# A change to a kernel

A Trainium2 kernel in Tile for eight cores. Each change is traced through the code before it is run; then its result is given, and at the end why.

## The reference

~~~python
import numpy as np
import jax
import jax.numpy as jnp
def _softmax(x, axis=-1):
    return jax.nn.softmax(x, axis=axis)
def _gelu(x):
    return jax.nn.gelu(x, approximate=True)
def _silu(x):
    return jax.nn.silu(x)
def _sigmoid(x):
    return jax.nn.sigmoid(x)
def _layernorm(x, axis=-1, eps=1e-05):
    m = jnp.mean(x, axis=axis, keepdims=True)
    v = jnp.var(x, axis=axis, keepdims=True)
    return (x - m) / jnp.sqrt(v + eps)
def _scatter_add(tgt, idx, src, axis=0):
    return tgt.at[idx].add(src)
def _segment_sum(src, seg, n):
    return jax.ops.segment_sum(src, seg, n)
kernel_name = 'mk_adj_preln_d1_adj_r2_1bc152'
def setup_float32(seed: int=0):
    np.random.seed(seed)
    _w = jnp.asarray
    def _rec_inputs():
        import jax
        import jax.numpy as jnp
        _gk = jax.random.key(0)
        x = -0.0002928 + 1 * jax.random.normal(jax.random.fold_in(_gk, 1), (4096, 256), jnp.float32)
        _w = (1.0 + jnp.arange(4096, dtype=jnp.float32)) ** (-0.5)
        _w = _w / _w.mean()
        _pij = jnp.clip(0.00195312 * _w[:, None] * _w[None, :], 0.0, 1.0)
        _a = jax.random.uniform(jax.random.fold_in(_gk, 2), (4096, 4096)) < _pij
        _a = jnp.logical_or(_a, jnp.swapaxes(_a, -1, -2))
        _a = jnp.logical_or(_a, jnp.eye(4096, dtype=bool))
        _af = _a.astype(jnp.float32)
        _af = _af * jax.random.uniform(jax.random.fold_in(_gk, 3), (4096, 4096), jnp.float32, 0.05, 5.41998)
        adj = _af
        return (x, adj)
    x, adj = _rec_inputs()
    def _L0_gnn_setup():
        import jax, jax.numpy as jnp
        import numpy as np
        N = 4096
        D = 256
        key = jax.random.key(0)
        ks = jax.random.split(key, 6)
        s = 1.0 / np.sqrt(D)
        return {'x': jax.random.normal(ks[0], (N, D), jnp.float32), 'spatial_encoding': jax.random.normal(ks[1], (N, N), jnp.float32), 'edge_encoding': jax.random.normal(ks[2], (N, N), jnp.float32), 'Wq': jax.random.normal(ks[3], (D, D), jnp.float32) * s, 'bq': jnp.zeros((D,), jnp.float32), 'Wk': jax.random.normal(ks[4], (D, D), jnp.float32) * s, 'bk': jnp.zeros((D,), jnp.float32), 'Wv': jax.random.normal(ks[5], (D, D), jnp.float32) * s, 'bv': jnp.zeros((D,), jnp.float32)}
    _L0_gnn_all = _L0_gnn_setup()
    _L0_gnn_in = {k: v for k, v in _L0_gnn_all.items() if k in ('Wq', 'bq', 'Wk', 'bk', 'Wv', 'bv')}
    del _L0_gnn_all
    return {'x': x, 'adj': adj, 'L0_gnn_Wq': _L0_gnn_in['Wq'], 'L0_gnn_bq': _L0_gnn_in['bq'], 'L0_gnn_Wk': _L0_gnn_in['Wk'], 'L0_gnn_bk': _L0_gnn_in['bk'], 'L0_gnn_Wv': _L0_gnn_in['Wv'], 'L0_gnn_bv': _L0_gnn_in['bv']}
def reference_float32(x, adj, L0_gnn_Wq, L0_gnn_bq, L0_gnn_Wk, L0_gnn_bk, L0_gnn_Wv, L0_gnn_bv):
    import jax
    import jax.numpy as jnp
    def _L0_gnn_ref(x, spatial_encoding, edge_encoding, Wq, bq, Wk, bk, Wv, bv):
        import jax, jax.numpy as jnp
        import numpy as np
        N = 4096
        D = 256
        q = x @ Wq.T + bq
        k = x @ Wk.T + bk
        v = x @ Wv.T + bv
        scale = 1.0 / jnp.sqrt(jnp.asarray(q.shape[-1], q.dtype))
        a = q @ k.T * scale + spatial_encoding + edge_encoding
        attn = jax.nn.softmax(a, axis=-1)
        return attn @ v
    h = jnp.maximum(_layernorm(x, axis=-1), 0.0)
    x = x + _L0_gnn_ref(h, adj, adj, L0_gnn_Wq, L0_gnn_bq, L0_gnn_Wk, L0_gnn_bk, L0_gnn_Wv, L0_gnn_bv)
    return x
_drawn_inputs = setup_float32
def setup_float32(seed=0):
    import zlib
    import numpy as np
    out = dict(_drawn_inputs(seed))
    spreads = {'L0_gnn_bq': (0.0, 0.71), 'L0_gnn_bk': (0.0, 0.8), 'L0_gnn_bv': (0.0, 0.1)}
    factors = {}
    for name, (base, spread) in spreads.items():
        noise = np.random.default_rng([zlib.crc32(name.encode()), seed]).standard_normal(out[name].shape)
        drawn = base * np.exp(spread * noise) if base else spread * noise
        out[name] = jnp.asarray(drawn.astype(out[name].dtype))
    for name, factor in factors.items():
        out[name] = (out[name] * factor).astype(out[name].dtype)
    return out
def setup_inputs():
    return {k: jnp.asarray(v).astype(jnp.bfloat16) for k, v in setup_float32(0).items()}
def reference(**inputs):
    out = reference_float32(**{k: v.astype(jnp.float32) for k, v in inputs.items()})
    return jax.tree.map(lambda v: v.astype(jnp.bfloat16), out)
~~~

## The kernel

This version passes the check below.

~~~python
import concourse.bass as bass
from concourse import mybir
from concourse.masks import make_identity
F32 = mybir.dt.float32
BF16 = mybir.dt.bfloat16
U32 = mybir.dt.uint32
ALU = mybir.AluOpType
ACTF = mybir.ActivationFunctionType
AX = mybir.AxisListType
ENG = mybir.EngineType
GROUPS = [list(range(8))]
def input_shard_spec():
    return {}
def kernel(tc, ins, outs):
    nc = tc.nc
    x, adj = ins["x"], ins["adj"]
    Wq, bq, Wk = ins["L0_gnn_Wq"], ins["L0_gnn_bq"], ins["L0_gnn_Wk"]
    Wv, bv = ins["L0_gnn_Wv"], ins["L0_gnn_bv"]
    out = outs[0]
    pid_sp = nc.sync.partition_id()
    def after(one, other):
        tc.add_manual_dep(
            one.ins, other.ins.name,
            mybir.DependencyInfo(mybir.DependencyClass.Sync, mybir.DependencyReason.DATA), reason="dma order",
        )
    with (
        tc.tile_pool(name="const", bufs=1) as cp,
        tc.tile_pool(name="work", bufs=3) as wp,
        tc.tile_pool(name="psS", bufs=3, space=bass.MemoryType.PSUM) as psS,
        tc.tile_pool(name="psO", bufs=1, space=bass.MemoryType.PSUM) as psO,
        tc.tile_pool(name="psM", bufs=1, space=bass.MemoryType.PSUM) as psM,
        tc.manual_schedule(engines={ENG.PE, ENG.Activation, ENG.DVE, ENG.SP}),
    ):
        def big(name):
            return psS.tile([128, 1024], F32, name=name, tag="s")
        def small(name, shape=(128, 4), dt=F32):
            return psM.tile(list(shape), dt, name=name, tag="m")
        wq_sb = cp.tile([128, 2, 256], BF16, name="wq_sb")
        wk_sb = cp.tile([128, 2, 256], BF16, name="wk_sb")
        nc.scalar.dma_start(out=wq_sb[:], in_=Wq[:, :].rearrange("(h p) d -> p h d", p=128))
        nc.scalar.dma_start(out=wk_sb[:], in_=Wk[:, :].rearrange("(h p) d -> p h d", p=128))
        pid_act = nc.scalar.partition_id()
        xq = cp.tile([128, 2, 2, 256], BF16, name="xq")
        xv = x[:, :].rearrange("(a r b i p) d -> b a i r (p d)", a=4, r=8, b=2, i=32, p=2)
        for b in range(2):
            eng, pid = (nc.sync, pid_sp) if b == 0 else (nc.scalar, pid_act)
            eng.dma_start(
                out=xq[:, b].rearrange("q p d -> q (p d)"),
                in_=xv[b][:, :, bass.ds(pid, 1), :].rearrange("a i r e -> a i (r e)"),
            )
        adj_sb = [cp.tile([128, 4, 1024], BF16, name=f"adj{m}") for m in range(4)]
        av = adj[:, :].rearrange("(m r t j) (a k) -> m t a j r k", m=4, r=8, t=4, j=32, a=4)
        def load_adj(m, t, eng=nc.sync, pid=pid_sp):
            return eng.dma_start(
                out=adj_sb[m][:, t, :],
                in_=av[m, t][:, :, bass.ds(pid, 1), :].rearrange("a j r k -> a j (r k)"),
            )
        wv_sb = cp.tile([128, 2, 256], BF16, name="wv_sb")
        brow = cp.tile([1, 256], BF16, name="brow")
        bvb = cp.tile([128, 256], BF16, name="bvb")
        bvb3 = cp.tile([128, 128], BF16, name="bvb3")
        for t in range(3):
            load_adj(0, t)
        nc.gpsimd.dma_start(out=wv_sb[:], in_=Wv[:, :].rearrange("(h p) d -> p h d", p=128))
        nc.gpsimd.dma_start(out=brow[:], in_=bq[:].rearrange("(o d) -> o d", o=1))
        load_adj(0, 3, nc.gpsimd, nc.gpsimd.partition_id())
        eps = cp.tile([128, 1], F32, name="eps")
        nc.vector.memset(eps[:], 1e-5)
        ones = cp.tile([1, 8], BF16, name="ones")
        nc.vector.memset(ones[:], 1.0)
        junk = cp.tile([128, 2], F32, name="junk")
        nc.scalar.activation(out=junk[:, 0:1], in_=eps[:], func=ACTF.Abs_reciprocal_sqrt)
        zeros = cp.tile([128, 512], BF16, name="zeros")
        nc.vector.memset(zeros[:], 0.0)
        warm = psO.tile([128, 512], F32, name="warm", tag="O")
        def keep_busy(n, cols=512):
            for _ in range(n):
                nc.tensor.matmul(warm[:, 0:cols], lhsT=zeros[:, 0:128], rhs=zeros[:, 0:cols], start=True, stop=True)
        keep_busy(9)
        mr = cp.tile([128, 32], BF16, name="mr")
        nc.gpsimd.memset(mr[:], 0.0)
        ident = cp.tile([128, 128], BF16, name="ident")
        make_identity(nc, ident[:])
        m2i = cp.tile([128, 4], BF16, name="m2i")
        nc.gpsimd.tensor_scalar(out=m2i[:], in0=ident[:, 0:4], scalar1=-2.0, scalar2=None, op0=ALU.mult)
        V_own = cp.tile([128, 4, 2, 129], BF16, name="V_own")
        nc.gpsimd.memset(V_own[:, :, :, 128:129], 1.0)
        def unit(m, h):
            return 2 * max(m - 1, 0) + h
        xr = cp.tile([128, 256], BF16, name="xr")
        xr3 = cp.tile([128, 6, 128], BF16, name="xr3")
        hT_own = cp.tile([128, 2, 2, 128, 2], BF16, name="hT_own")
        sts, mvs, rss, hns = [], [], [], []
        for b in range(2):
            sts.append(wp.tile([128, 2, 6], F32, name="st", tag="st", bufs=2))
            mvs.append(wp.tile([128, 2, 2], F32, name="mv", tag="mv", bufs=2))
            rss.append(wp.tile([128, 2], F32, name="rs", tag="rs", bufs=2))
            hns.append(wp.tile([128, 2, 256], BF16, name="hn", tag="hn", bufs=2))
        def ln_stats(b, p):
            nc.vector.bn_stats(out=sts[b][:, p, :], in_=xq[:, b, p, :])
        def ln_std(b):
            for p in range(2):
                nc.vector.bn_aggr(out=mvs[b][:, p, :], in_=sts[b][:, p, :])
            nc.scalar.activation(
                out=rss[b][:], in_=mvs[b][:, :, 1], func=ACTF.Abs_reciprocal_sqrt, bias=eps[:], scale=1.0
            )
        def ln_scale(b):
            for p in range(2):
                nc.vector.tensor_scalar(
                    out=hns[b][:, p, :], in0=xq[:, b, p, :], scalar1=mvs[b][:, p, 0:1], scalar2=rss[b][:, p : p + 1],
                    op0=ALU.subtract, op1=ALU.mult,
                )
        def ln_flip(b, p):
            hps = psS.tile([128, 2, 128], BF16, name="hps", tag="s")
            for dh in range(2):
                nc.tensor.transpose(hps[:, dh, :], hns[b][:, p, 128 * dh : 128 * dh + 128], ident[:])
            return nc.scalar.activation(out=hT_own[:, b, :, :, p], in_=hps[:], func=ACTF.Relu)
        bqc = cp.tile([128, 2], BF16, name="bqc")
        bp = cp.tile([128, 2], F32, name="bp")
        ln_stats(0, 0)
        ln_stats(0, 1)
        ln_std(0)
        ln_scale(0)
        ln_stats(1, 0)
        ln_stats(1, 1)
        ln_flip(0, 0)
        ln_flip(0, 1)
        ln_std(1)
        ln_scale(1)
        A = cp.tile([128, 2, 256], BF16, name="A")
        aps = big("aps")
        for mh in range(2):
            for kh in range(2):
                nc.tensor.matmul(
                    aps[:, 256 * mh : 256 * mh + 256], lhsT=wq_sb[:, kh, 128 * mh : 128 * mh + 128],
                    rhs=wk_sb[:, kh, :], start=(kh == 0), stop=(kh == 1),
                )
        bps = small("bps")
        for h in range(2):
            nc.tensor.matmul(
                bps[:, h : h + 1], lhsT=brow[:, 128 * h : 128 * h + 128], rhs=ones[:, 0:1], start=True, stop=True
            )
        nc.scalar.copy(out=A[:].rearrange("d h e -> d (h e)"), in_=aps[:, 0:512])
        keep_busy(3)
        ln_flip(1, 0)
        last_relu = ln_flip(1, 1)
        wvT = cp.tile([128, 2, 256], BF16, name="wvT")
        wps = psS.tile([128, 2, 256], BF16, name="wps", tag="s")
        for vh in range(2):
            for dh in range(2):
                nc.tensor.transpose(
                    wps[:, dh, 128 * vh : 128 * vh + 128], wv_sb[:, vh, 128 * dh : 128 * dh + 128], ident[:]
                )
        nc.scalar.copy(out=wvT[:], in_=wps[:])
        nc.scalar.activation(out=junk[:, 1:2], in_=rss[1][:, 0:1], func=ACTF.Exp)
        nc.vector.tensor_copy(out=bqc[:], in_=bps[:, 0:2])
        bps2 = small("bps2")
        for eh in range(2):
            for kh in range(2):
                nc.tensor.matmul(
                    bps2[:, eh : eh + 1], lhsT=wk_sb[:, kh, 128 * eh : 128 * eh + 128], rhs=bqc[:, kh : kh + 1],
                    start=(kh == 0), stop=(kh == 1),
                )
        nc.vector.tensor_copy(out=bp[:], in_=bps2[:, 0:2])
        qp = cp.tile([128, 2, 2, 128, 2], BF16, name="qp")
        def q_proj(b):
            qps = big("qps")
            for eh in range(2):
                for dh in range(2):
                    nc.tensor.matmul(
                        qps[:, 256 * eh : 256 * eh + 256], lhsT=A[:, dh, 128 * eh : 128 * eh + 128],
                        rhs=hT_own[:, b, dh].rearrange("d c p -> d (c p)"), start=(dh == 0), stop=(dh == 1),
                    )
            for eh in range(2):
                nc.vector.tensor_scalar(
                    out=qp[:, eh, b].rearrange("e c p -> e (c p)"), in0=qps[:, 256 * eh : 256 * eh + 256],
                    scalar1=bp[:, eh : eh + 1], scalar2=1.0 / 32.0, op0=ALU.add, op1=ALU.mult,
                )
        q_proj(0)
        q_proj(1)
        vps = big("vps")
        for b in range(2):
            for p in range(2):
                for dh in range(2):
                    nc.tensor.matmul(
                        vps[:, 512 * b + 256 * p : 512 * b + 256 * p + 256], lhsT=hT_own[:, b, dh, :, p],
                        rhs=wvT[:, dh, :], start=(dh == 0), stop=(dh == 1),
                    )
        nc.scalar.copy(out=V_own[:, :, :, 0:128], in_=vps[:].rearrange("q (m c v) -> q m c v", m=4, c=2))
        hT = cp.tile([128, 8, 2, 2, 4, 64], BF16, name="hT")
        V = cp.tile([128, 8, 4, 2, 129], BF16, name="V")
        xb = cp.tile([128, 256], F32, name="xb")
        xb3 = cp.tile([128, 6, 128], F32, name="xb3")
        Stile, mxs, Sbs, Ps, PTs, Os = {}, {}, {}, {}, {}, {}
        mps, nps, nm = {}, {}, {}
        def open_group(m):
            if m not in mxs:
                mxs[m] = wp.tile([128, 3, 4], BF16, name="mx", tag="mx", bufs=4)
        def open_sb(m, t):
            if (m, t) not in Sbs:
                Sbs[m, t] = wp.tile([128, 1024], F32, name="sb", tag="sb", bufs=9)
        def qk_bank(m, t, S, rhs, dhs=range(2)):
            c0 = 32 * m + 16 * (t % 2)
            for dh in dhs:
                for a in range(4):
                    nc.tensor.matmul(
                        S[32 * a : 32 * a + 32, :],
                        lhsT=qp[:, dh, t // 2, c0 : c0 + 16, :].rearrange("e c p -> e (c p)"), rhs=rhs(dh, a),
                        start=(dh == 0), stop=(dh == 1), tile_position=(0, 32 * a),
                    )
        pairs = [[(2, 0)], [(3, 0)], [(0, 1), (1, 1)], [(2, 1)], [(3, 1)]]
        banks = {}
        def half_bank(t, b):
            if (t, b) not in banks:
                pair = [p for p in pairs if (t, b) in p]
                if pair:
                    S = big("S2")
                    for i, key in enumerate(pair[0]):
                        banks[key] = S[:, 512 * i : 512 * i + 512]
                elif t == 0:
                    banks[t, b] = psO.tile([128, 512], F32, name="S0", tag="O")[:]
                else:
                    banks[t, b] = small("S1", (128, 512))[:]
            return banks[t, b]
        def qk_half(m, t, b, dhs=range(2)):
            qk_bank(m, t, half_bank(t, b), lambda dh, a: hT[:, :, b, dh, a, :], dhs)
        def add_half(m, t, b):
            open_group(m)
            open_sb(m, t)
            return nc.vector.tensor_tensor_reduce(
                out=Sbs[m, t][:].rearrange("q (r b c) -> q r b c", r=8, b=2)[:, :, b, :],
                in0=banks[t, b].rearrange("q (r c) -> q r c", r=8),
                in1=adj_sb[m][:, t, :].rearrange("q (r b c) -> q r b c", r=8, b=2)[:, :, b, :],
                scale=1.0, scalar=-3.0e38, op0=ALU.add, op1=ALU.max, accum_out=mxs[m][:, 1 + b, t : t + 1],
            )
        def join_halves(m, t0, t1):
            return nc.vector.tensor_tensor(
                out=mxs[m][:, 0, t0:t1], in0=mxs[m][:, 1, t0:t1], in1=mxs[m][:, 2, t0:t1], op=ALU.max
            )
        def qk(m, t):
            Stile[m, t] = big("S")
            for h in range(2):
                qk_bank(
                    m, t, Stile[m, t][:, 512 * h : 512 * h + 512], lambda dh, a: hT[:, 4 * h : 4 * h + 4, :, dh, a, :]
                )
        def add(m, t):
            open_group(m)
            open_sb(m, t)
            nc.vector.tensor_tensor_reduce(
                out=Sbs[m, t][:], in0=Stile[m, t][:], in1=adj_sb[m][:, t, :],
                scale=1.0, scalar=-3.0e38, op0=ALU.add, op1=ALU.max, accum_out=mxs[m][:, 0, t : t + 1],
            )
        def mx_flip(m, t0, t1):
            mps[m, t0] = small("mps", (4, 128))
            nc.tensor.matmul(
                mps[m, t0][0 : t1 - t0], lhsT=mxs[m][:, 0, t0:t1], rhs=ident[:], start=True, stop=True,
                tile_position=(0, 0),
            )
        def mx_fold(m, t0, t1):
            n = t1 - t0
            nc.vector.tensor_reduce(
                out=mr[0:n], in_=mps[m, t0][0:n].rearrange("t (a j) -> t j a", a=4), axis=AX.X, op=ALU.max
            )
        def mx_back(m, t0, t1):
            n = t1 - t0
            nps[m, t0] = small("nps")
            for a in range(4):
                nc.tensor.matmul(
                    nps[m, t0][32 * a : 32 * a + 32, 0:n], lhsT=mr[:], rhs=m2i[:, 0:n],
                    start=True, stop=True, tile_position=(0, 32 * a),
                )
        def mx_out(m, t0, t1):
            nm[m] = nm.get(m) or wp.tile([128, 4], F32, name="nm", tag="nm", bufs=4)
            nc.scalar.copy(out=nm[m][:, t0:t1], in_=nps[m, t0][:, 0 : t1 - t0])
        def expo(m, t):
            Ps[m, t] = wp.tile([128, 1024], BF16, name="P", tag="P", bufs=6)
            nc.scalar.activation(
                out=Ps[m, t][:], in_=Sbs[m, t][:], func=ACTF.Exp, bias=nm[m][:, t : t + 1], scale=2.0
            )
        def flip(m, t):
            if m not in PTs:
                PTs[m] = cp.tile([128, 16, 4, 32], U32, name=f"PT{m}")
            nc.vector.transpose(
                out=PTs[m][:, :, t, :], in_=Ps[m, t][:].bitcast(U32).rearrange("q (b i) -> q b i", i=32)
            )
        def values(m, ks):
            PTb = PTs[m][:].bitcast(BF16).rearrange("k b t (j p) -> k b t j p", p=2)
            if m not in Os:
                Os[m] = psO.tile([128, 2, 129], F32, name="O", tag="O")
            for k in ks:
                b, r, p = k // 16, (k // 2) % 8, k % 2
                for t in range(4):
                    nc.tensor.matmul(
                        Os[m][32 * t : 32 * t + 32].rearrange("q c v -> q (c v)"), lhsT=PTb[:, 2 * r + b, t, :, p],
                        rhs=V[:, r, 2 * b + p].rearrange("k c v -> k (c v)"),
                        start=(k == 0), stop=(k == 31), tile_position=(0, 32 * t),
                    )
        def values_half(m, h, ks):
            PTb = PTs[m][:].bitcast(BF16).rearrange("k b t (j p) -> k b (t j) p", p=2)
            if (m, h) not in Os:
                pool, tag = (psO, "O") if m == 0 or (m, h) == (2, 0) else (psS, "s")
                Os[m, h] = pool.tile([128, 129], F32, name="Oh", tag=tag)
            for k in ks:
                b, r, p = k // 16, (k // 2) % 8, k % 2
                for c in range(2):
                    nc.tensor.matmul(
                        Os[m, h][64 * c : 64 * c + 64, :], lhsT=PTb[:, 2 * r + b, 64 * h : 64 * h + 64, p],
                        rhs=V[:, r, 2 * b + p, c, :], start=(k == 0), stop=(k == 31), tile_position=(0, 64 * c),
                    )
        every = cp.tile([128, 8, 256], BF16, name="every")
        ob = cp.tile([128, 256], BF16, name="ob")
        ri = cp.tile([128, 7], F32, name="ri")
        every3 = cp.tile([64, 6, 8, 256], BF16, name="every3")
        ob3 = cp.tile([128, 6, 128], BF16, name="ob3")
        def recip(m):
            nc.vector.reciprocal(out=ri[:, 6:7], in_=Os[m][:, 0, 128:129])
        def norm(m):
            ot = wp.tile([128, 256], F32, name="ot", tag="ot", bufs=2)
            nc.scalar.activation(
                out=ot[:].rearrange("q (c v) -> q c v", c=2), in_=Os[m][:, :, 0:128], func=ACTF.Copy, scale=ri[:, 6:7]
            )
            nc.gpsimd.tensor_tensor(out=ob[:], in0=ot[:], in1=xb[:], op=ALU.add)
        def recip_half(m, h):
            u = unit(m, h)
            nc.vector.reciprocal(out=ri[:, u : u + 1], in_=Os[m, h][:, 128:129])
        def norm_half_act(m, h):
            u = unit(m, h)
            ot = wp.tile([128, 128], F32, name="oth", tag="oth", bufs=2)
            nc.scalar.activation(out=ot[:], in_=Os[m, h][:, 0:128], func=ACTF.Copy, scale=ri[:, u : u + 1])
            nc.gpsimd.tensor_tensor(out=ob3[:, u, :], in0=ot[:], in1=xb3[:, u, :], op=ALU.add)
        def norm_half(m, h):
            u = unit(m, h)
            recip_half(m, h)
            return nc.vector.scalar_tensor_tensor(
                out=ob3[:, u, :], in0=Os[m, h][:, 0:128], scalar=ri[:, u : u + 1], in1=xb3[:, u, :],
                op0=ALU.mult, op1=ALU.add,
            )
        with tc.collective(replica_groups=GROUPS, shared_outs=[hT[:], V[:]], sems=5) as cc:
            s = cc.sems
            n, trig = [], []
            for k, (b, d0, d1) in enumerate([(0, 0, 2), (1, 0, 1), (1, 1, 2)]):
                n.append(cc.remote_dma_broadcast_einops(
                    hT[:, :, b, d0:d1].rearrange("d r h a c -> d r (h a c)"),
                    hT_own[:, b, d0:d1].rearrange("d h c p -> d (h c p)"),
                    remote_sem=s[k], repeat="R p f -> S p R f",
                ))
                trig.append(cc.last_trigger)
                cc.wait_inc(s[k], n[k], acquire=[hT[:, :, b, d0:d1]])
            for t in range(4):
                load_adj(1, t) if t else after(load_adj(1, t), last_relu)
            qk_half(0, 0, 0)
            qk_half(0, 2, 0)
            add_half(0, 0, 0)
            qk_half(0, 1, 0)
            v_gate = add_half(0, 2, 0)
            for b in range(2):
                n.append(cc.remote_dma_broadcast_einops(
                    V[:, :, 2 * b : 2 * b + 2].rearrange("d r m c v -> d r (m c v)"),
                    V_own[:, 2 * b : 2 * b + 2].rearrange("d m c v -> d (m c v)"),
                    remote_sem=s[3 + b], repeat="R p f -> S p R f",
                ))
                trig.append(cc.last_trigger)
                after(trig[-1], v_gate)
            qk_half(0, 3, 0)
            add_half(0, 1, 0)
            qk_half(0, 3, 1, [0])
            qk_half(0, 0, 1, [0])
            add_half(0, 3, 0)
            qk_half(0, 1, 1, [0])
            qk_half(0, 3, 1, [1])
            qk_half(0, 1, 1, [1])
            add_half(0, 3, 1)
            qk_half(0, 0, 1, [1])
            qk_half(0, 2, 1, [0])
            qk_half(0, 2, 1, [1])
            add_half(0, 1, 1)
            qk(1, 2)
            add_half(0, 0, 1)
            add_half(0, 2, 1)
            qk(1, 1)
            adj_gate = join_halves(0, 0, 4)
            after(load_adj(2, 0), adj_gate)
            for t in range(1, 4):
                load_adj(2, t)
            nc.sync.dma_start(
                out=xr[:],
                in_=x[1024:2048, :].rearrange("(r q) d -> q r d", r=8)[:, bass.ds(pid_sp, 1), :].rearrange(
                    "q r d -> q (r d)"
                ),
            )
            nc.sync.dma_start(out=bvb[:], in_=bv[:].rearrange("(o d) -> o d", o=1).to_broadcast([128, 256]))
            for t in range(4):
                load_adj(3, t)
            for m in (0, 2, 3):
                for c in range(2):
                    nc.sync.dma_start(
                        out=xr3[64 * c : 64 * c + 64, unit(m, 0) : unit(m, 0) + 2],
                        in_=x[1024 * m : 1024 * m + 1024, :].rearrange(
                            "(r h q) (c d) -> c q r h d", r=8, h=2, c=2
                        )[c][:, bass.ds(pid_sp, 1)].rearrange("q r h d -> q (r h) d"),
                    )
            nc.sync.dma_start(
                out=bvb3[:], in_=bv[:].rearrange("(c o d) -> c o d", c=2, o=1).to_broadcast([2, 64, 128])
            )
            for b in range(2):
                cc.wait_inc(s[3 + b], n[3 + b], acquire=[V[:, :, 2 * b : 2 * b + 2]])
        xb_add = nc.gpsimd.tensor_tensor(
            out=xb[:], in0=xr[:], in1=bvb[:], op=ALU.add
        )
        after(xb_add, trig[4])
        xb3_add = nc.gpsimd.tensor_tensor(
            out=xb3[:], in0=xr3[:], in1=bvb3[:].unsqueeze(1).to_broadcast([128, 6, 128]), op=ALU.add
        )
        after(xb3_add, trig[4])
        with tc.collective(replica_groups=GROUPS, shared_outs=[every[:], every3[:]], sems=7) as cc:
            def send(m):
                n = cc.remote_dma_broadcast_einops(every[:], ob[:], remote_sem=cc.sems[6], repeat="R p f -> S p R f")
                cc.wait_inc(cc.sems[6], n, acquire=[every[:]])
            def send_half(m, h):
                n, u = 0, unit(m, h)
                for c in range(2):
                    n += cc.remote_dma_broadcast_einops(
                        every3[:, u, :, 128 * c : 128 * c + 128], ob3[64 * c : 64 * c + 64, u, :],
                        remote_sem=cc.sems[u], repeat="R p f -> S p R f",
                    )
                cc.wait_inc(cc.sems[u], n, acquire=[every3[:, u]])
            add(1, 2)
            mx_flip(0, 0, 4)
            qk(1, 0)
            mx_fold(0, 0, 4)
            add(1, 1)
            mx_back(0, 0, 4)
            qk(1, 3)
            mx_out(0, 0, 4)
            expo(0, 1)
            add(1, 0)
            qk(2, 0)
            expo(0, 2)
            add(1, 3)
            qk(2, 1)
            expo(0, 0)
            flip(0, 1)
            qk(2, 3)
            expo(0, 3)
            flip(0, 0)
            mx_flip(1, 0, 4)
            flip(0, 2)
            values_half(0, 0, range(0, 8))
            flip(0, 3)
            values_half(0, 0, range(8, 16))
            mx_fold(1, 0, 4)
            values_half(0, 0, range(16, 24))
            add(2, 0)
            values_half(0, 0, range(24, 32))
            mx_back(1, 0, 4)
            recip_half(0, 0)
            qk(2, 2)
            add(2, 1)
            norm_half_act(0, 0)
            send_half(0, 0)
            mx_out(1, 0, 4)
            expo(1, 2)
            values_half(0, 1, range(0, 8))
            add(2, 3)
            values_half(0, 1, range(8, 16))
            expo(1, 1)
            values_half(0, 1, range(16, 24))
            add(2, 2)
            values_half(0, 1, range(24, 32))
            expo(1, 3)
            qk(3, 0)
            flip(1, 1)
            expo(1, 0)
            flip(1, 3)
            mx_flip(2, 0, 4)
            qk(3, 1)
            recip_half(0, 1)
            mx_fold(2, 0, 4)
            flip(1, 2)
            flip(1, 0)
            mx_back(2, 0, 4)
            qk(3, 3)
            mx_out(2, 0, 4)
            norm_half_act(0, 1)
            send_half(0, 1)
            expo(2, 3)
            add(3, 0)
            values(1, range(0, 4))
            expo(2, 2)
            values(1, range(4, 8))
            add(3, 1)
            values(1, range(8, 12))
            expo(2, 0)
            values(1, range(12, 16))
            flip(2, 2)
            values(1, range(16, 20))
            flip(2, 3)
            expo(2, 1)
            mx_flip(3, 0, 2)
            qk(3, 2)
            mx_fold(3, 0, 2)
            add(3, 3)
            mx_back(3, 0, 2)
            values_half(2, 1, range(0, 8))
            mx_out(3, 0, 2)
            expo(3, 1)
            add(3, 2)
            values_half(2, 1, range(8, 16))
            values(1, range(20, 24))
            expo(3, 0)
            flip(2, 1)
            mx_flip(3, 2, 4)
            values(1, range(24, 28))
            mx_fold(3, 2, 4)
            values(1, range(28, 32))
            mx_back(3, 2, 4)
            values_half(2, 1, range(16, 24))
            recip(1)
            flip(2, 0)
            norm(1)
            send(1)
            values_half(2, 1, range(24, 32))
            mx_out(3, 2, 4)
            flip(3, 0)
            expo(3, 3)
            values_half(2, 0, range(0, 8))
            flip(3, 1)
            values_half(2, 0, range(8, 16))
            expo(3, 2)
            flip(3, 3)
            values_half(2, 0, range(16, 32))
            norm_half(2, 1)
            send_half(2, 1)
            values_half(3, 0, range(0, 8))
            norm_half(2, 0)
            send_half(2, 0)
            values_half(3, 0, range(8, 16))
            flip(3, 2)
            values_half(3, 0, range(16, 32))
            values_half(3, 1, range(0, 8))
            norm_half(3, 0)
            send_half(3, 0)
            values_half(3, 1, range(8, 32))
            last_norm = norm_half(3, 1)
            send_half(3, 1)
            for m, h in ((0, 0), (0, 1), (1, None), (2, 1), (2, 0), (3, 0), (3, 1)):
                if h is None:
                    nc.sync.dma_start(
                        out=out[1024 * m : 1024 * m + 1024, :].rearrange("(r q) d -> q r d", r=8), in_=every[:]
                    )
                    continue
                store = nc.sync.dma_start(
                    out=out[1024 * m : 1024 * m + 1024, :].rearrange("(r h q) d -> h q r d", r=8, h=2)[h],
                    in_=every3[:, unit(m, h)],
                )
                if (m, h) in ((2, 0), (3, 0)):
                    after(store, last_norm)
~~~

## The check

Each version is built for the chip and then run in the instruction-level simulator with its race detector on. The run must end, and the outputs must be finite and agree with the reference within bounds. A version can fail by a data race, a semaphore race, a deadlock, NaN or inf, wrong values, a read of memory that it has not written, or a refusal by the build. The simulator fills memory that was never written with NaN and refuses most reads of bytes that still belong to an earlier tile. Tile gives a tile its slot at its first write; tiles of one tag take their slots in the order in which the code first writes them, while other ready work may be reordered; a deadlock over slots is found when the kernel is built.

## Change 1, to the kernel above

~~~diff
--- before.py
+++ after.py
@@ -250,6 +250,28 @@
                 out=Sbs[m, t][:], in0=Stile[m, t][:], in1=adj_sb[m][:, t, :],
                 scale=1.0, scalar=-3.0e38, op0=ALU.add, op1=ALU.max, accum_out=mxs[m][:, 0, t : t + 1],
             )
+        Scs, Shs = {}, {}
+        def copy_out(m, t):
+            open_group(m)
+            open_sb(m, t)
+            Scs[m, t] = wp.tile([128, 1024], F32, name="sc", tag="sc", bufs=2)
+            nc.scalar.copy(out=Scs[m, t][:], in_=Stile[m, t][:])
+        def sum16(m, t):
+            Shs[m, t] = wp.tile([128, 1024], BF16, name="sh", tag="sh", bufs=2)
+            nc.gpsimd.tensor_tensor(out=Shs[m, t][:], in0=Scs[m, t][:], in1=adj_sb[m][:, t, :], op=ALU.add)
+        def sum32(m, t):
+            nc.gpsimd.tensor_tensor(out=Sbs[m, t][:], in0=Scs[m, t][:], in1=adj_sb[m][:, t, :], op=ALU.add)
+        def max16(m, t):
+            nc.vector.tensor_scalar(
+                out=Shs[m, t][:], in0=Shs[m, t][:], scalar1=0.0, scalar2=-3.0e38, op0=ALU.add, op1=ALU.max,
+                accum_out=mxs[m][:, 0, t : t + 1],
+            )
+        def bias_whole():
+            nc.gpsimd.tensor_tensor(out=xb[:], in0=xr[:], in1=bvb[:], op=ALU.add)
+        def bias_halves():
+            nc.gpsimd.tensor_tensor(
+                out=xb3[:], in0=xr3[:], in1=bvb3[:].unsqueeze(1).to_broadcast([128, 6, 128]), op=ALU.add
+            )
         def mx_flip(m, t0, t1):
             mps[m, t0] = small("mps", (4, 128))
             nc.tensor.matmul(
@@ -279,7 +301,7 @@
             )
         def flip(m, t):
             if m not in PTs:
-                PTs[m] = cp.tile([128, 16, 4, 32], U32, name=f"PT{m}")
+                PTs[m] = wp.tile([128, 16, 4, 32], U32, name="PT", tag="PT", bufs=3)
             nc.vector.transpose(
                 out=PTs[m][:, :, t, :], in_=Ps[m, t][:].bitcast(U32).rearrange("q (b i) -> q b i", i=32)
             )
@@ -314,20 +336,24 @@
         ob3 = cp.tile([128, 6, 128], BF16, name="ob3")
         def recip(m):
             nc.vector.reciprocal(out=ri[:, 6:7], in_=Os[m][:, 0, 128:129])
+        ots = {}
         def norm(m):
-            ot = wp.tile([128, 256], F32, name="ot", tag="ot", bufs=2)
+            ot = ots[m] = wp.tile([128, 256], F32, name="ot", tag="ot", bufs=2)
             nc.scalar.activation(
                 out=ot[:].rearrange("q (c v) -> q c v", c=2), in_=Os[m][:, :, 0:128], func=ACTF.Copy, scale=ri[:, 6:7]
             )
-            nc.gpsimd.tensor_tensor(out=ob[:], in0=ot[:], in1=xb[:], op=ALU.add)
+        def resid(m):
+            nc.gpsimd.tensor_tensor(out=ob[:], in0=ots[m][:], in1=xb[:], op=ALU.add)
         def recip_half(m, h):
             u = unit(m, h)
             nc.vector.reciprocal(out=ri[:, u : u + 1], in_=Os[m, h][:, 128:129])
         def norm_half_act(m, h):
             u = unit(m, h)
-            ot = wp.tile([128, 128], F32, name="oth", tag="oth", bufs=2)
+            ot = ots[m, h] = wp.tile([128, 128], F32, name="oth", tag="oth", bufs=2)
             nc.scalar.activation(out=ot[:], in_=Os[m, h][:, 0:128], func=ACTF.Copy, scale=ri[:, u : u + 1])
-            nc.gpsimd.tensor_tensor(out=ob3[:, u, :], in0=ot[:], in1=xb3[:, u, :], op=ALU.add)
+        def resid_half(m, h):
+            u = unit(m, h)
+            nc.gpsimd.tensor_tensor(out=ob3[:, u, :], in0=ots[m, h][:], in1=xb3[:, u, :], op=ALU.add)
         def norm_half(m, h):
             u = unit(m, h)
             recip_half(m, h)
@@ -350,8 +376,7 @@
                 load_adj(1, t) if t else after(load_adj(1, t), last_relu)
             qk_half(0, 0, 0)
             qk_half(0, 2, 0)
-            add_half(0, 0, 0)
-            qk_half(0, 1, 0)
+            qk_half(0, 3, 0)
             v_gate = add_half(0, 2, 0)
             for b in range(2):
                 n.append(cc.remote_dma_broadcast_einops(
@@ -361,23 +386,26 @@
                 ))
                 trig.append(cc.last_trigger)
                 after(trig[-1], v_gate)
-            qk_half(0, 3, 0)
+            qk_half(0, 1, 0)
+            add_half(0, 3, 0)
+            qk_half(0, 2, 1, [0])
+            qk_half(0, 3, 1, [0])
+            add_half(0, 0, 0)
+            qk_half(0, 0, 1, [0])
+            qk_half(0, 2, 1, [1])
+            qk_half(0, 3, 1, [1])
+            add_half(0, 2, 1)
+            qk_half(0, 1, 1, [0])
+            qk_half(0, 1, 1, [1])
+            qk_half(0, 0, 1, [1])
+            add_half(0, 3, 1)
+            qk(2, 0)
+            add_half(0, 1, 1)
+            add_half(0, 0, 1)
+            qk(1, 2)
+            copy_out(2, 0)
             add_half(0, 1, 0)
-            qk_half(0, 3, 1, [0])
-            qk_half(0, 0, 1, [0])
-            add_half(0, 3, 0)
-            qk_half(0, 1, 1, [0])
-            qk_half(0, 3, 1, [1])
-            qk_half(0, 1, 1, [1])
-            add_half(0, 3, 1)
-            qk_half(0, 0, 1, [1])
-            qk_half(0, 2, 1, [0])
-            qk_half(0, 2, 1, [1])
-            add_half(0, 1, 1)
-            qk(1, 2)
-            add_half(0, 0, 1)
-            add_half(0, 2, 1)
-            qk(1, 1)
+            qk(1, 3)
             adj_gate = join_halves(0, 0, 4)
             after(load_adj(2, 0), adj_gate)
             for t in range(1, 4):
@@ -404,14 +432,6 @@
             )
             for b in range(2):
                 cc.wait_inc(s[3 + b], n[3 + b], acquire=[V[:, :, 2 * b : 2 * b + 2]])
-        xb_add = nc.gpsimd.tensor_tensor(
-            out=xb[:], in0=xr[:], in1=bvb[:], op=ALU.add
-        )
-        after(xb_add, trig[4])
-        xb3_add = nc.gpsimd.tensor_tensor(
-            out=xb3[:], in0=xr3[:], in1=bvb3[:].unsqueeze(1).to_broadcast([128, 6, 128]), op=ALU.add
-        )
-        after(xb3_add, trig[4])
         with tc.collective(replica_groups=GROUPS, shared_outs=[every[:], every3[:]], sems=7) as cc:
             def send(m):
                 n = cc.remote_dma_broadcast_einops(every[:], ob[:], remote_sem=cc.sems[6], repeat="R p f -> S p R f")
@@ -426,117 +446,126 @@
                 cc.wait_inc(cc.sems[u], n, acquire=[every3[:, u]])
             add(1, 2)
             mx_flip(0, 0, 4)
+            qk(1, 1)
+            mx_fold(0, 0, 4)
+            add(1, 3)
+            mx_back(0, 0, 4)
             qk(1, 0)
-            mx_fold(0, 0, 4)
-            add(1, 1)
-            mx_back(0, 0, 4)
-            qk(1, 3)
             mx_out(0, 0, 4)
             expo(0, 1)
+            add(1, 1)
+            qk(3, 0)
+            expo(0, 0)
             add(1, 0)
-            qk(2, 0)
+            qk(2, 2)
             expo(0, 2)
-            add(1, 3)
+            flip(0, 0)
             qk(2, 1)
-            expo(0, 0)
             flip(0, 1)
-            qk(2, 3)
             expo(0, 3)
-            flip(0, 0)
+            flip(0, 2)
             mx_flip(1, 0, 4)
-            flip(0, 2)
             values_half(0, 0, range(0, 8))
+            copy_out(3, 0)
             flip(0, 3)
+            sum16(2, 0)
             values_half(0, 0, range(8, 16))
             mx_fold(1, 0, 4)
             values_half(0, 0, range(16, 24))
-            add(2, 0)
+            add(2, 1)
             values_half(0, 0, range(24, 32))
             mx_back(1, 0, 4)
+            qk(2, 3)
             recip_half(0, 0)
-            qk(2, 2)
-            add(2, 1)
+            add(2, 2)
+            sum32(2, 0)
             norm_half_act(0, 0)
-            send_half(0, 0)
             mx_out(1, 0, 4)
-            expo(1, 2)
+            expo(1, 0)
             values_half(0, 1, range(0, 8))
             add(2, 3)
             values_half(0, 1, range(8, 16))
-            expo(1, 1)
+            expo(1, 3)
             values_half(0, 1, range(16, 24))
-            add(2, 2)
+            sum16(3, 0)
+            max16(2, 0)
             values_half(0, 1, range(24, 32))
-            expo(1, 3)
-            qk(3, 0)
-            flip(1, 1)
-            expo(1, 0)
+            expo(1, 2)
             flip(1, 3)
             mx_flip(2, 0, 4)
             qk(3, 1)
+            mx_fold(2, 0, 4)
+            flip(1, 0)
+            expo(1, 1)
+            bias_whole()
             recip_half(0, 1)
-            mx_fold(2, 0, 4)
-            flip(1, 2)
-            flip(1, 0)
             mx_back(2, 0, 4)
-            qk(3, 3)
+            qk(3, 2)
+            max16(3, 0)
             mx_out(2, 0, 4)
             norm_half_act(0, 1)
+            flip(1, 1)
+            expo(2, 3)
+            bias_halves()
+            qk(3, 3)
+            flip(1, 2)
+            expo(2, 0)
+            flip(2, 3)
+            values(1, range(0, 4))
+            add(3, 1)
+            values(1, range(4, 8))
+            resid_half(0, 0)
+            send_half(0, 0)
+            expo(2, 2)
+            values(1, range(8, 12))
+            resid_half(0, 1)
             send_half(0, 1)
-            expo(2, 3)
-            add(3, 0)
-            values(1, range(0, 4))
-            expo(2, 2)
-            values(1, range(4, 8))
-            add(3, 1)
-            values(1, range(8, 12))
-            expo(2, 0)
+            add(3, 3)
+            sum32(3, 0)
             values(1, range(12, 16))
+            expo(2, 1)
+            values(1, range(16, 20))
+            mx_flip(3, 0, 2)
             flip(2, 2)
-            values(1, range(16, 20))
-            flip(2, 3)
-            expo(2, 1)
-            mx_flip(3, 0, 2)
-            qk(3, 2)
+            values(1, range(20, 28))
             mx_fold(3, 0, 2)
-            add(3, 3)
+            add(3, 2)
             mx_back(3, 0, 2)
             values_half(2, 1, range(0, 8))
             mx_out(3, 0, 2)
             expo(3, 1)
-            add(3, 2)
             values_half(2, 1, range(8, 16))
-            values(1, range(20, 24))
-            expo(3, 0)
             flip(2, 1)
             mx_flip(3, 2, 4)
-            values(1, range(24, 28))
+            values(1, range(28, 32))
+            expo(3, 0)
             mx_fold(3, 2, 4)
-            values(1, range(28, 32))
+            flip(2, 0)
             mx_back(3, 2, 4)
             values_half(2, 1, range(16, 24))
             recip(1)
-            flip(2, 0)
+            mx_out(3, 2, 4)
+            values_half(2, 1, range(24, 32))
+            flip(3, 0)
             norm(1)
-            send(1)
-            values_half(2, 1, range(24, 32))
-            mx_out(3, 2, 4)
-            flip(3, 0)
             expo(3, 3)
             values_half(2, 0, range(0, 8))
+            resid(1)
+            send(1)
             flip(3, 1)
             values_half(2, 0, range(8, 16))
-            expo(3, 2)
-            flip(3, 3)
-            values_half(2, 0, range(16, 32))
             norm_half(2, 1)
             send_half(2, 1)
+            expo(3, 2)
+            values_half(2, 0, range(16, 32))
             values_half(3, 0, range(0, 8))
             norm_half(2, 0)
             send_half(2, 0)
             values_half(3, 0, range(8, 16))
+            flip(3, 3)
+            values_half(3, 0, range(16, 24))
             flip(3, 2)
-            values_half(3, 0, range(16, 32))
+            values_half(3, 0, range(24, 32))
             values_half(3, 1, range(0, 8))
             norm_half(3, 0)
             send_half(3, 0)
~~~

### Trace

1. Hunks, in order.
 - Helpers: `copy_out` (ACT, PSUM to the new tag "sc", F32, 2 slots), `sum16` (Pool, new tag "sh", BF16, 2 slots), `sum32` (Pool, into tag "sb"), `max16` (DVE, into `mxs`), and `bias_whole`/`bias_halves`.
 - `PT`: four const tiles become tag "PT" with 3 slots.
 - `norm` and `norm_half_act` lose their Pool add to `resid` and `resid_half`, through `ots`.
 - First collective: half-tile order changed; `qk(2, 0)`, `copy_out(2, 0)` and `qk(1, 3)` come in.
 - `xb_add` and `xb3_add` are removed with their two `after(..., trig[4])`.
 - Main schedule reordered; tiles (2,0) and (3,0) go by the new route.

2. SBUF space, bytes per partition, padded to 32.
 - Const without PT: wq, wk and xq 4096; adj 32768; wv, brow, bvb and bvb3 2304; eps, ones and junk 96; zeros 1024; mr, ident and m2i 352; V_own 2080; xr and xr3 2048; hT_own 2048; bqc and bp 64; A and wvT 2048; qp 2048; hT 16384; V 16512; xb and xb3 4096; every 4096; ob and ri 544; every3 24576; ob3 1536. Sum 118720.
 - Work: st, mv, rs and hn 2304; mx 128; sb 36864; nm 128; P 12288; ot and oth 3072; PT 3 × 8192 = 24576; sc 8192; sh 4096. Sum 91648.
 - Total 210368. The Trainium skill's SBUF page leaves about 208 KiB = 212992 after the descriptor scratch. About 2.6 KB remains, provided the collective reserves nothing large; the old total was 206272.

3. New operands. `copy_out` is ACT reading a two-bank F32 tile and writing SBUF. `sum16` and `sum32` have Pool reading F32 and BF16 from SBUF only, which respects the rule on the Trainium skill's PSUM page that GpSimd cannot touch PSUM. `max16` is a DVE `tensor_scalar`, in place at identical addresses, so no shifted overlap arises. Does its `accum_out` fold by max? The printed lines give `scalar2=-3.0e38, op1=ALU.max`, the same pair that `add` uses for its fold; the builder's definition is not printed. Rounding the sums to BF16 before the max gives the same BF16 max, since rounding is monotone and `mxs` is BF16 already.

4. PSUM tag "s", 3 slots, from the half tiles. First writes: (2,0) half, (3,0) half, (2,1) half, (3,1) half, then the pair [(0,1),(1,1)].
 - The (3,1) half needs `add_half(0, 2, 0)`, and the pair needs `add_half(0, 3, 0)`; both are on DVE earlier.
 - `qk(2, 0)` needs `add_half(0, 2, 1)`; `qk(1, 2)` needs `add_half(0, 3, 1)`; `qk(1, 3)` needs `add_half(0, 1, 1)` and `add_half(0, 0, 1)`. All are written before.
 - Every b=1 half runs `[0]` then `[1]` once, each in its own bank, with the four `a` tiles in separate quadrants. No `start` clears another open group.

5. "s" in the main part.
 - `qk(1, 1)` takes the slot of S(2,0), freed by `copy_out(2, 0)`; `qk(1, 0)` follows `add(1, 2)`; `qk(3, 0)` follows `add(1, 3)`; `qk(2, 2)` follows `add(1, 1)`; `qk(2, 1)` follows `add(1, 0)`.
 - `qk(2, 3)` waits for `copy_out(3, 0)`. On ACT that follows `expo(0, 3)`, which needs `Sbs[0, 3]`, `nm[0]` and a P slot. No link leads back to `qk(2, 3)`.
 - `qk(3, 1)`, `qk(3, 2)` and `qk(3, 3)` follow adds (2,1), (2,2) and (2,3). The late `Oh` tiles follow adds of m=3. No cycle.

6. psM and psO. `S1` is freed by `add_half(0, 1, 0)`, now the last half add, before `join_halves` and hence before `mx_flip(0, 0, 4)`. All eight half maxima precede that join. Each later `mps`/`nps` pair is released by its `mx_fold` and `mx_out` before the next `mx_flip`. In psO, S0 frees at `add_half(0, 0, 0)`, Oh(0,0) at `norm_half_act(0, 0)`, Oh(0,1) at `norm_half_act(0, 1)` before `values(1, range(0, 4))`, and O(1) at `norm(1)` before `values_half(2, 0, range(0, 8))`.

7. Tag "sb", 9 slots, by first write: (0,2), (0,3), (0,0), (0,1), (1,2), (1,3), (1,1), (1,0), (2,1). The tenth, (2,2), takes (0,1). Does `sum32(2, 0)` on the unordered Pool block the next DVE write? It takes the slot of (0,0), read last by `expo(0, 0)`, already earlier on ACT, and its input is `copy_out(2, 0)`. `add(2, 3)` then takes (0,2). Later (3,1), (3,3), (3,0) and (3,2) take (0,3), (1,0), (1,3) and (1,2), each after its `expo`. `open_sb` in `copy_out` writes nothing, so it takes no slot.

8. Tag "P", 6 slots: (0,1), (0,0), (0,2), (0,3), (1,0), (1,3), then (1,2) after `flip(0, 0)`, (1,1) after `flip(0, 1)`, (2,3) after `flip(0, 2)`, (2,0) after `flip(0, 3)`, (2,2) after `flip(1, 3)`, (2,1) after `flip(1, 0)`, (3,1) after `flip(1, 1)`, (3,0) after `flip(1, 2)`, (3,3) after `flip(2, 3)`, (3,2) after `flip(2, 2)`. Each flip stands earlier.

9. PT with 3 slots. PT3 reuses PT0 at `flip(3, 0)`; PT0's last reader is `values_half(0, 1, range(24, 32))`, far earlier on PE. Could a stale part of the slot be read? `values_half(3, 0)` takes t 0 and 1, after `flip(3, 0)` and `flip(3, 1)`; `values_half(3, 1)` takes t 2 and 3, after `flip(3, 3)` and `flip(3, 2)`. For m=2, h=1 follows `flip(2, 3)` and `flip(2, 2)`, and h=0 follows `flip(2, 1)` and `flip(2, 0)`. `values(1)` follows four flips, and its ranges 0-20, 20-28, 28-32 cover k once.

10. Maxima and exponentials. `mx_flip(2, 0, 4)` follows adds 1, 2, 3 and `max16(2, 0)`. `mx_flip(3, 0, 2)` follows `max16(3, 0)` and `add(3, 1)`; `mx_flip(3, 2, 4)` follows adds 3 and 2. `expo(2, 0)` and `expo(3, 0)` follow their `sum32`. `max16(3, 0)` waits for Pool's `sum16(3, 0)`, which needs `copy_out(3, 0)` and an adjacency load gated only by `join_halves`.

11. Removed dependencies on `trig[4]`. If Pool ran `bias_whole` before the V trigger, it would wait for `xr`, whose load follows `adj_gate`. That gate needs hT but no V, so no cross-core cycle forms. `bias_whole` precedes `resid(1)`, and `bias_halves` precedes both `resid_half` and every `norm_half`. `ots` is filled before each `resid`; "oth" holds two tiles in two slots.

12. Sends. Each `send_half` has a `sems[u]` of its own and follows its writer of `ob3`; `send(1)` follows `resid(1)`. `sum32(3, 0)` stands after two sends, but those need only tiles of m=0 on every core, so even a Pool-side wait cannot close a loop.

13. Weighing. No printed line gives a fault. The riskiest new access is PT3 over PT0, closed by `values_half(0, 1, range(24, 32))` standing before `flip(3, 0)`. What remains open is the narrow SBUF margin and the unprinted fold rule of `accum_out`. The forecast is a pass.

Verdict before the run: it passes the check (chance of passing: 83 in 100).

### Result

The version passed the check.

## Why change 1 passed

A near version produced NaN or inf:

~~~text
concourse.bass_interp.WorkerFailure: Worker process crashed during simulation: 1 (exit code 1), 2 (exit code 1), 3 (exit code 1), 4 (exit code 1), 6 (exit code 1), 7 (exit code 1), 8 (exit code 1)
Worker 1 raised bass_rust.NonfiniteError: adj0_122 has 123 nan elements, 0.18768310546875%
(The other workers' errors are in this exception's `raised`, and on stderr.)
~~~

From that version to this one:

~~~diff
--- before.py
+++ after.py
@@ -255,12 +255,11 @@
             open_group(m)
             open_sb(m, t)
-            k = 2 * (len(Scs) % 2)
-            Scs[m, t] = adj_sb[0][:, k : k + 2, :].rearrange("q t k -> q (t k)").bitcast(F32)
-            nc.scalar.copy(out=Scs[m, t], in_=Stile[m, t][:])
+            Scs[m, t] = wp.tile([128, 1024], F32, name="sc", tag="sc", bufs=2)
+            nc.scalar.copy(out=Scs[m, t][:], in_=Stile[m, t][:])
         def sum16(m, t):
             Shs[m, t] = wp.tile([128, 1024], BF16, name="sh", tag="sh", bufs=2)
-            nc.gpsimd.tensor_tensor(out=Shs[m, t][:], in0=Scs[m, t], in1=adj_sb[m][:, t, :], op=ALU.add)
+            nc.gpsimd.tensor_tensor(out=Shs[m, t][:], in0=Scs[m, t][:], in1=adj_sb[m][:, t, :], op=ALU.add)
         def sum32(m, t):
-            nc.gpsimd.tensor_tensor(out=Sbs[m, t][:], in0=Scs[m, t], in1=adj_sb[m][:, t, :], op=ALU.add)
+            nc.gpsimd.tensor_tensor(out=Sbs[m, t][:], in0=Scs[m, t][:], in1=adj_sb[m][:, t, :], op=ALU.add)
         def max16(m, t):
             nc.vector.tensor_scalar(
@@ -303,5 +302,5 @@
         def flip(m, t):
             if m not in PTs:
-                PTs[m] = cp.tile([128, 16, 4, 32], U32, name=f"PT{m}")
+                PTs[m] = wp.tile([128, 16, 4, 32], U32, name="PT", tag="PT", bufs=3)
             nc.vector.transpose(
                 out=PTs[m][:, :, t, :], in_=Ps[m, t][:].bitcast(U32).rearrange("q (b i) -> q b i", i=32)
~~~

The riskiest place is the F32 scratch of `copy_out(2, 0)`. `copy_out(2, 0)` is written one line before `add_half(0, 1, 0)`, which still reads `adj_sb[0][:, 1, :]`, half b=0. The line that keeps this right is `Scs[m, t] = wp.tile([128, 1024], F32, name="sc", tag="sc", bufs=2)`: the scratch has bytes of its own. Only two such tiles exist, (2,0) and (3,0), so the two slots are never reused.

In the near version, `k` is 0 for the first copy, so scores went into `adj_sb[0][:, 0:2, :]`. Tile makes a read wait for an earlier write of the same bytes, so `add_half(0, 1, 0)` then read F32 score bits as BF16 adjacency.

The message fits that read: 123 is 0.18768% of 65536, and the `in1` of `add_half` has 128 × 8 × 64 = 65536 elements. Half are low words of F32 values; if their bits are nearly random, about one in 256 of those is NaN, roughly 127 in all. The message names only the tensor `adj0_122`, so the instruction is inferred, but the count fits closely. The second copy, with k = 2, hits t = 2 and 3 after all their reads. That the copy stands before the read comes from the code; that the read then gets the copied bytes comes from how Tile tracks dependencies.

On a chip. No chip run of this version is shown, and a pass in the simulator leaves that open.

The trace in hindsight. The forecast was right. No single step decided it; steps 4 to 10 together closed slots and order. The SBUF sum of 210368 and the old 206272 recount correctly. Step 12 is false: "those need only tiles of m=0 on every core". `resid_half` also reads `xb3`, which `bias_halves` writes whole from `xr3` for m = 0, 2 and 3 and from `bvb3`; those loads wait, through `adj_gate`, only for the earlier broadcasts of hT and for none of the output sends, so no loop follows. Step 13 ranked PT3 over PT0 as riskiest, while the lifetime of "sc" was listed in step 1 but never walked. Step 3 rested on an unprinted fold rule and step 2 on the collective reserving little; the build and the pass settle both for the checker.

To carry over. When a new scratch write is placed among old operations, check every later read of the bytes it takes: a view over an input buffer is safe only after the last read of those bytes in program order, while a separate tile with enough slots removes the question.
